# A change to a kernel

A Trainium2 kernel in raw Bass. Each change is traced through the code before it is run; then its result is given, and at the end why.

## The inputs

From the reference program:

~~~python
kernel_name = 'mk_adaln_attn_ffn_d1_seqx_r4_b869f1'
~~~

The reference program's inputs, by name, type and shape:

~~~text
x: float32 [32, 64, 256]
cond_256: float32 [32, 64]
L0_cond_rms_w: float32 [256]
L0_cond_wg_W: float32 [256, 8]
L0_cond_wg_b: float32 [8]
L0_cond_gg_W: float32 [64, 8]
L0_cond_gg_b: float32 [8]
L0_cond_W1: float32 [8, 256, 512]
L0_cond_b1: float32 [8, 512]
L0_cond_W2: float32 [8, 512, 512]
L0_cond_b2: float32 [8, 512]
L0_cond_W3: float32 [8, 512, 256]
L0_cond_b3: float32 [8, 256]
L0_attn_Wq: float32 [256, 1024]
L0_attn_bq: float32 [1024]
L0_attn_Wk: float32 [256, 1024]
L0_attn_bk: float32 [1024]
L0_attn_Wv: float32 [256, 1024]
L0_attn_bv: float32 [1024]
L0_attn_Wo: float32 [1024, 256]
L0_attn_bo: float32 [256]
L0_cond2_Wqkv: float32 [768, 256]
L0_cond2_bqkv: float32 [768]
L0_cond2_Wout: float32 [256, 256]
L0_cond2_bout: float32 [256]
L0_cond2_Wc1: float32 [256, 320]
L0_cond2_bc1: float32 [256]
L0_cond2_Wc2: float32 [16, 256]
L0_cond2_bc2: float32 [16]
L0_cond2_We1: float32 [256, 64]
L0_cond2_be1: float32 [256]
L0_cond2_We2: float32 [256, 256]
L0_cond2_be2: float32 [256]
L0_cond2_ln_g: float32 [256]
L0_cond2_ln_b: float32 [256]
L0_ffn_weight: float32 [256, 256]
L0_ffn_bias: float32 [256]
L0_ffn_delta_w: float32 [256, 8]
L0_ffn_delta_act: float32 [1]
~~~

## The kernel

This version passes the check below. Parts that the changes do not touch are left out, as marked.

~~~python
from contextlib import ExitStack
import numpy as np
import concourse.bass as bass
from concourse import mybir
F32 = mybir.dt.float32
BF16 = mybir.dt.bfloat16
I32 = mybir.dt.int32
ALU = mybir.AluOpType
ACT = mybir.ActivationFunctionType
X = mybir.AxisListType.X
P = 128
BATCH, SEQ, HID, COND = 32, 64, 256, 64
TOK = BATCH * SEQ
TT = TOK // P
KH = HID // P
EXP, MID, TOPK = 8, 512, 2
KM = MID // P
# ... lines 18 to 25 stand in the diff
LN2 = float(np.log(2.0))
FI = 0.3 * 0.7
RMS_EPS, LN_EPS, MOD_EPS = 1e-6, 1e-5, 1e-8
TINY, FP4_MAX = 1e-30, 6.0
# ... lines 30 to 37 stand in the diff
def offsets(fields):
    out, at = {}, 0
    for name, width in fields.items():
        out[name] = (at, at + width)
        at += width
    return out, at
def exists(t, n):
    return not isinstance(t, int) or 0 <= t < n
def later(t):
    return not isinstance(t, int) or t > 0
class Steps:
    def __init__(self, engine, sem, base=0):
        self.engine, self.sem, self.base, self.n = engine, sem, base, 0
# ... lines 51 to 54 left out
def build(nc, t_in, out):
    ctx = ExitStack()
    with ctx:
        sb = lambda name, shape, dt=F32: ctx.enter_context(nc.sbuf_tensor(name, shape, dt))
        sem = lambda name: ctx.enter_context(nc.semaphore(name))
# ... lines 60 to 64 left out
        wv = sb("wv", [P, KH, H1 * D1])
        wo = sb("wo", [P, C1, HID])
        col_off, col_n = offsets(COLS)
# ... lines 68 to 83 stand in the diff
        tile_expert = sb("tile_expert", [1, SLOT_TILES], I32)
        act_inv = sb("act_inv", [P, 2])
        maskb = sb("maskb", [P, TT * EXP], BF16)
# ... lines 87 to 89 left out
        h1_t = sb("h1_t", [P, KM, P])
        h2 = sb("h2", [P, MID])
        h2_t = sb("h2_t", [P, KM, P])
# ... lines 93 to 98 stand in the diff
            def __init__(self, at, end):
                self.at, self.end = at, end
            def __call__(self, *shape, parts=P):
# ... lines 102 to 112 left out
        x_t = r(KH, TOK)
# ... lines 114 to 139 left out
        setup_rows = r(set_n)
        we2 = r(KH, HID)
        f_hid = r(KH, BATCH)
# ... lines 143 to 184 stand in the diff
        w1_loaded = sem("w1_loaded")
        ffn_loaded = sem("ffn_loaded")
        consts_set = sem("consts_set")
        ident_set = sem("ident_set")
        mask_set = sem("mask_set")
# ... lines 190 to 207 left out
        falog_set = sem("falog_set")
        faexp_set = sem("faexp_set")
# ... lines 210 to 216 stand in the diff
        wqt_ps = sem("wqt_ps")
# ... lines 218 to 239 left out
        qk_set = sem("qk_set")
        v_ps = sem("v_ps")
        vb_set = sem("vb_set")
        v_set = sem("v_set")
        s1_ps = sem("s1_ps")
        exp1_set = sem("exp1_set")
        p1_set = sem("p1_set")
        pt1_ps = sem("pt1_ps")
        pt1_set = sem("pt1_set")
        ctx_ps = sem("ctx_ps")
        ctx_set = sem("ctx_set")
        o_ps = sem("o_ps")
        ob_set = sem("ob_set")
# ... lines 253 to 255 left out
        x1t_set = sem("x1t_set")
        qk2_ps = sem("qk2_ps")
        qk2_set = sem("qk2_set")
        v2_ps = sem("v2_ps")
# ... lines 260 to 266 stand in the diff
        u2_set = sem("u2_set")
        exp2_set = sem("exp2_set")
        p2_set = sem("p2_set")
        pt2_ps = sem("pt2_ps")
        pt2_set = sem("pt2_set")
        out2_ps = sem("out2_ps")
        out2_set = sem("out2_set")
# ... lines 274 to 276 left out
        xqt_set = sem("xqt_set")
        f_ps = sem("f_ps")
        fin_set = sem("fin_set")
# ... lines 280 to 287 left out
        hot_set = sem("hot_set")
# ... lines 289 to 303 stand in the diff
            sp.dma_start(w_delta, t_in["ffn_dw"].rearrange("(k p) n -> p k n", p=P)).then_inc(ffn_loaded, 16)
            def expert(e):
                at = e * E_SIZE
                for name, off, k, n in (("w1", W1_AT, KH, MID), ("w2", W2_AT, KM, MID), ("w3", W3_AT, KM, HID)):
                    sp.dma_start(arena[:, at + off:at + off + k * n].rearrange("p (k n) -> p k n", n=n),
                                 t_in[name][e].rearrange("(k p) n -> p k n", p=P)).then_inc(moe_loaded, 16)
            for e in range(EXP):
                if e == 0:
                    expert(e)
                    sp.dma_start(b3[:, :], t_in["b3"].to_broadcast([P, EXP * HID])).then_inc(b3_loaded, 16)
                    continue
                sp.wait_ge(moe_loaded, 48 * e)
# ... lines 316 to 324 left out
            for dst, name in ((wq2, "wq2"), (wk2, "wk2"), (wv2, "wv2"), (wc1, "wc1"), (wout2, "wout2")):
                sp.dma_start(dst, t_in[name].rearrange("(k p) n -> p k n", p=P)).then_inc(l2w_loaded, 16)
            sp.dma_start(x_in, t_in["x"][0:P, :]).then_inc(x_tile, 16)
            with sp.Fori(0, TT - 1) as t:
                sp.wait_ge(x1_set, t + 1)
                sp.dma_start(x_in, t_in["x"][bass.ds((t + 1) * P, P), :]).then_inc(x_tile, 16)
                sp.wait_ge(fin_set, t + 1)
                sp.dma_start(out[bass.ds(t * P, P), :], fin).then_inc(stored, 16)
            sp.wait_ge(fin_set, TT)
            sp.dma_start(out[(TT - 1) * P:TT * P, :], fin).then_inc(stored, 16)
            sp.wait_ge(stored, 16 * (TT + 1))
        @block.gpsimd
        def _(pool):
# ... lines 338 to 351 stand in the diff
                               pattern=[[1, P]], channel_multiplier=-1).then_inc(consts_set, 1)
            pool.wait_ge(consts_set, 9)
            for half in range(2):
                if half:
                    pool.wait_ge(mask_set, 1)
# ... lines 357 to 365 stand in the diff
                    pool.wait_ge(xt_ps, j)
                pool.indirect_dma_start(
# ... lines 368 to 375 stand in the diff
                if t:
                    pool.wait_ge(m_set, t)
                for c in range(TOPK):
                    pool.indirect_dma_start(
                        out=yg[:, c, :], out_offset=None, in_=expert_out,
                        in_offset=bass.IndirectOffsetOnAxis(ap=slot_of[:, c, t:t + 1], axis=0)).then_inc(y_gathered, 16)
        @block.tensor
        def _(pe):
            mm = pe.matmul
# ... lines 385 to 428 left out
            pe_tab = col("pe").rearrange("p (k n) -> p k n", k=KH)
            for k in range(KH):
# ... lines 431 to 442 stand in the diff
                    last = pe.transpose(ps[:, 5, k * HID + o * P:k * HID + (o + 1) * P], w_q[:, o, k * P:(k + 1) * P], ident[:, :])
# ... lines 444 to 451 left out
            def layer1(j):
# ... lines 453 to 455 left out
                at = e * E_SIZE + W1_AT
# ... lines 457 to 471 left out
            def layer3(j):
# ... lines 473 to 476 left out
                at = e * E_SIZE + W3_AT
# ... lines 478 to 498 left out
            for j in range(SLOT_TILES - 3, SLOT_TILES + 1):
# ... lines 500 to 521 stand in the diff
                            last = mm(ps[:, b, c * P:(c + 1) * P], wt[:, k, f:f + P], m_t[:, k, :],
# ... lines 523 to 643 stand in the diff
                if l2:
# ... lines 645 to 648 left out
                    l2_hidden(t - 1)
# ... lines 650 to 657 stand in the diff
                if ahead:
# ... lines 659 to 686 left out
        def _(act):
# ... lines 688 to 717 left out
            def relu(dst, b, bias, ready, done, j):
                e = act.value_load(tile_expert[0:1, bass.ds(j, 1)], min_val=0, max_val=EXP - 1)
                act.wait_ge(ready, j + 1)
                at = col_off[bias][0]
# ... lines 722 to 740 left out
            def l1_m(t):
                act.wait_ge(mt_ps, t + 1)
                act.copy(m_t, ps[:, 0, 0:KH * P].rearrange("p (k q) -> p k q", k=KH)).then_inc(mt_set, 1)
            def l1_q_or_k(t, dst, bias, at):
                for n in range(2):
# ... lines 746 to 766 stand in the diff
            def l1_x1t(t):
                act.wait_ge(x1t_ps, t + 1)
                act.copy(x1_t, ps[:, 2, 0:KH * P].rearrange("p (k q) -> p k q", k=KH)).then_inc(x1t_set, 1)
# ... lines 770 to 793 stand in the diff
                    l1_exp(t)
# ... lines 795 to 825 left out
        def _(dve):
# ... lines 827 to 932 left out
            ts(f_s[:, 2:3], f_s[:, 1:2], 1.0 / HID, LN_EPS, ALU.mult, ALU.add).then_inc(fvar_set, 1)
# ... lines 934 to 941 left out
            step(tt(f_a, f_a, srow("ln_g"), ALU.mult))
            tt(f_a, f_a, srow("ln_b"), ALU.add).then_inc(fp_set, 1)
# ... lines 944 to 963 stand in the diff
            two = lambda ap: ap.rearrange("p k n -> p (k n)")
# ... lines 965 to 968 left out
            dve.tensor_copy(wffn[:, :, :], ps[:, 5, :].rearrange("p (k o) -> p k o", k=KH)).then_inc(setup_done, 1)
            def copy_out(dst, b, ready, done, j):
                dve.wait_ge(ready, j + 1)
                dve.tensor_copy(dst[:, :], bank(b)).then_inc(done, 1)
# ... lines 973 to 988 left out
            with dve.Fori(2, SLOT_TILES - 3) as j:
# ... lines 990 to 1078 stand in the diff
                    l1_softmax(t, step)
# ... lines 1080 to 1090 stand in the diff
                    l1_ctx(t, step)
# ... lines 1092 to 1097 left out
                    l1_v(t + 1, step)
# ... lines 1099 to 1105 stand in the diff
                inner = Steps(dve, dve_step, step.n + LOOP_STEPS * (t - 2))
# ... lines 1107 to 1111 left out
def kernel(x, cond_256, L0_cond_rms_w, L0_cond_wg_W, L0_cond_wg_b, L0_cond_gg_W, L0_cond_gg_b, L0_cond_W1, L0_cond_b1,
# ... lines 1113 to 1118 left out
    a = np.asarray
    c = np.ascontiguousarray
# ... lines 1121 to 1142 stand in the diff
    aug = dict(
        cond=np.concatenate([a(cond_256).T, one, one]),
        gg=np.concatenate([a(L0_cond_gg_W), a(L0_cond_wg_b)[None], a(L0_cond_gg_b)[None]]),
        wc1=np.pad(np.concatenate([wc1[:, HID:].T, a(L0_cond2_bc1)[None]]), ((0, 1), (0, 0))),
        we1=np.pad(np.concatenate([a(L0_cond2_We1).T, a(L0_cond2_be1)[None]]), ((0, 1), (0, 0))))
    join = lambda d, fields, axis: c(np.concatenate([d[name] for name in fields], axis=axis))
# ... lines 1149 to 1160 stand in the diff
            for name, v in arrays.items()}
# ... lines 1162 to 1165 left out
~~~

## The check

Each version is built for the chip and then run in the instruction-level simulator with its race detector on. The run must end, and the outputs must be finite and agree with the reference within bounds. A version can fail by a data race, a semaphore race, a deadlock, NaN or inf, wrong values, a read of memory that it has not written, or a refusal by the build. The simulator fills memory that was never written with NaN and refuses most reads of bytes that still belong to an earlier tile. The race detector takes semaphore waits and drains, with what follows from them, as order. Queue order serves between TensorE's matmuls and transposes, except in the row-tile case below; on another engine it does not order a compute instruction's write after an earlier compute instruction's read, whatever the distance. It also counts as data races, when nothing orders them, two engines on one PSUM bank and 32-partition quadrant, reads included; two matmuls from different row tiles of one tiling mode into one bank and quadrant; and two Pool instructions in which different Q7 cores both read or both write the same 16 partitions, the cores being counted from each operand's start partition. A wait on an engine's compute instruction covers its earlier compute instructions. Most reads of SBUF or PSUM bytes last written under another tensor's name are refused, padding included.

## Change 1, to the kernel above

~~~diff
--- before.py
+++ after.py
@@ -18,8 +18,10 @@
 SLOT_TILES = -(-((TOPK * TOK + EXP * (P - 1)) // P) // 2) * 2
 H1, D1 = 16, 64
 C1 = H1 * D1 // P
-H2, D2, PAD2 = 16, 16, 32
-C2 = H2 * PAD2 // P
+H2, D2 = 16, 16
+C2 = H2 * D2 // P
+PAIR = 2 * D2
+HALF = H1 // 2
 GATE_PAD = 32
 BLK = 32
 NBLK = HID // BLK
@@ -30,8 +32,9 @@
 ROUND = 1.5 * 2.0 ** 22
 NEG = -3.0e38
 EXPONENT = 0x7F800000
-COLS = dict(rms=KH, wg=KH * EXP, b1=EXP * KM, b2=EXP * KM, bq=C1, bk=C1, bq2=C2, bk2=C2, wc2=KH * H2, pe=KH * SEQ)
-ROWS = dict(bv=H1 * D1, bo=HID, bv2=H2 * PAD2, bout=HID, bffn=HID, bc2=H2, delta=1)
+COLS = dict(rms=KH, wg=KH * EXP, b1=EXP * KM, b2=EXP * KM, bq=C1, bk=C1, bq2=C2, bk2=2 * C2, wc2=KH * H2, pe=KH * SEQ)
+ROWS = dict(bo=HID, bout=HID, bffn=HID, bc2=H2, delta=1)
+HALF_ROWS = dict(bv=HALF * D1, bv2=HALF * D2)
 SETUP_ROWS = dict(be2=HID, ln_g=HID, ln_b=HID)
 AUG = dict(cond=BATCH, gg=EXP, wc1=HID, we1=HID)
 AUG_K = COND + 2
@@ -68,16 +71,17 @@
         cols = sb("cols", [P, col_n])
         row_off, row_n = offsets(ROWS)
         rows = sb("rows", [P, row_n])
+        half_off, half_n = offsets(HALF_ROWS)
+        half_rows = sb("half_rows", [P, half_n])
         aug_off, aug_n = offsets(AUG)
         aug = sb("aug", [AUG_K, aug_n])
         b3 = sb("b3", [P, EXP * HID])
-        field_t = sb("field_t", [P, TT, P])
+        field_t = sb("field_t", [P, BATCH])
         wffn = sb("wffn", [P, KH, HID])
         ident = sb("ident", [P, P])
         before = sb("before", [P, P], BF16)
         ones = sb("ones", [P, P], BF16)
         causal = sb("causal", [P, SEQ])
-        blockd = sb("blockd", [P, P])
         weight_of = sb("weight_of", [P, TOPK, TT])
         slot_of = sb("slot_of", [P, TOPK, TT], I32)
         slot_tok = sb("slot_tok", [P, SLOT_TILES], I32)
@@ -93,6 +97,7 @@
         y = sb("y", [P, HID])
         col = lambda name: cols[:, col_off[name][0]:col_off[name][1]]
         row = lambda name: rows[:, row_off[name][0]:row_off[name][1]]
+        half_row = lambda name: half_rows[:, half_off[name][0]:half_off[name][1]]
         part = lambda name, k: aug[0:k, aug_off[name][0]:aug_off[name][1]]
         W1_AT, W2_AT, W3_AT, E_SIZE = 0, KH * MID, KH * MID + KM * MID, 4096
         class Region:
@@ -143,42 +148,44 @@
         f_a, f_b, f_c = (r(HID, parts=BATCH) for _ in range(3))
         f_s = r(8, parts=BATCH)
         f_t = r(KH, BATCH)
-        fa, fa_max = r(SEQ, parts=BATCH), r(4, parts=BATCH)
-        fa_col = r(TT)
+        fa, fa_max = r(P, parts=BATCH), r(4, parts=BATCH)
         lo_hot = r(TOPK * TT * P // 2).bitcast(BF16).rearrange("p (n q) -> p n q", q=P)
         hi_hot = r(TOPK * TT * SLOT_TILES // 2).bitcast(BF16).rearrange("p (n j) -> p n j", j=SLOT_TILES)
         hi_ids = r(TOPK * TT * SLOT_TILES).bitcast(BF16).rearrange("p (n h j) -> p n h j", h=2, j=SLOT_TILES)
-        field = x_t[:, 0, :].rearrange("p (i q) -> p i q", q=P)
         w_raw, w_delta = r(KH, HID), r(KH, NBLK)
         w_q, w_tmp, w_mag = (x_t[:, 1, n * 512:(n + 1) * 512].rearrange("p (k n) -> p k n", k=KH) for n in range(3))
         w_amax, w_scale, w_inv = r(KH, NBLK), r(KH, NBLK), r(KH, NBLK)
         srow = lambda name: setup_rows[0:BATCH, set_off[name][0]:set_off[name][1]]
         MOE_EARLY = SETUP_FROM
         r = Region(0, EXP * E_SIZE)
-        wq2, wk2, wv2 = (r(KH, H2 * PAD2) for _ in range(3))
+        wq2, wk2, wv2 = r(KH, HID), r(KH, 2 * HID), r(KH, HID)
         wc1 = r(KH, HID)
         wout2 = r(C2, HID)
         yg = r(TOPK, HID)
         m_rows, m_t = r(HID), r(KH, P)
-        q_t, k_t, v = r(C1, P), r(C1, P), r(H1 * D1)
-        e1 = r(H1, SEQ)
-        p1, pt1 = r(H1, P), r(H1, P)
+        q_t, k_t = r(C1, P), r(C1, P)
+        v = r(2, HALF * D1)
+        v2 = r(2 * HALF, PAIR).rearrange("p (s m) d -> p s m d", s=2)
+        e1, p1 = r(H1, SEQ), r(H1, SEQ)
+        pt1 = r(HALF, P)
         z1, r1 = r(H1), r(H1)
         ctx_t = r(C1, P)
         o_rows, x_in, x1, x1_bias, x1_t = r(HID), r(HID), r(HID), r(HID), r(KH, P)
-        q2_t, k2_t, v2 = r(C2, P), r(C2, P), r(H2 * PAD2)
+        q2_t, k2_t = r(C2, P), r(2 * C2, P)
         hc_t = r(KH, P)
         zc, ez, coh, mx2, z2, r2 = (r(H2) for _ in range(6))
-        u2 = r(H2, SEQ)
-        p2, pt2 = r(H2, P), r(H2, P)
+        u2, p2 = r(H2, SEQ), r(H2, SEQ)
+        pt2 = r(HALF, P)
         out2_t = r(C2, P)
         a_rows, q_tmp, q_mag, xq, fin = (r(HID) for _ in range(5))
         q_amax, q_scale, q_inv = (r(NBLK) for _ in range(3))
         xq_t = r(KH, P)
         ps = ctx.enter_context(nc.psum_tensor("ps", [P, 8, 512], F32))
         bank = lambda b, n=512, parts=P: ps[0:parts, b, 0:n]
-        s1_all = ps[:, 0:4, :].rearrange("p b (h k) -> p (b h) k", h=4)
-        s2_all = ps[:, 4:8, :].rearrange("p b (h k) -> p (b h) k", h=4)
+        two_banks = lambda b: (ps[:, b, :], ps[:, (b + 1) % 4 if b < 4 else b + 1, :])
+        slot = lambda banks, j: banks[j // 8][:, j % 8 * SEQ:(j % 8 + 1) * SEQ]
+        S1, T1, S2, T2 = two_banks(3), two_banks(1), two_banks(4), two_banks(6)
+        heads = lambda bank_: bank_.rearrange("p (h k) -> p h k", k=SEQ)
         xt_loaded = sem("xt_loaded")
         small_loaded = sem("small_loaded")
         moe_loaded = sem("moe_loaded")
@@ -210,7 +217,6 @@
         fa_set = sem("fa_set")
         fat_ps = sem("fat_ps")
         field_set = sem("field_set")
-        fieldt_ps = sem("fieldt_ps")
         tanh_set = sem("tanh_set")
         pow_set = sem("pow_set")
         wq_set = sem("wq_set")
@@ -260,7 +266,6 @@
         v2_set = sem("v2_set")
         hc_ps = sem("hc_ps")
         hc_set = sem("hc_set")
-        z_ps = sem("z_ps")
         z_set = sem("z_set")
         ez_set = sem("ez_set")
         s2_ps = sem("s2_ps")
@@ -289,15 +294,18 @@
         ids_ps = sem("ids_ps")
         ids_set = sem("ids_set")
         a_set = sem("a_set")
-        p_zeroed = sem("p_zeroed")
+        v2_zeroed = sem("v2_zeroed")
         block = ctx.enter_context(nc.Block())
-        SMALL = 3
+        SMALL = 5
         @block.sync
         def _(sp):
             sp.dma_start(cols[:, :], t_in["cols"]).then_inc(cols_loaded, 16)
             sp.dma_start(x_t, t_in["x_t"].rearrange("(k p) n -> p k n", p=P)).then_inc(xt_loaded, 16)
             sp.dma_start(aug[:, :], t_in["aug"]).then_inc(aug_loaded, 16)
             sp.dma_start(rows[:, :], t_in["rows"].to_broadcast([P, row_n])).then_inc(small_loaded, 16)
+            for half in range(2):
+                sp.dma_start(half_rows[half * SEQ:(half + 1) * SEQ, :],
+                             t_in["half_rows"][half:half + 1, :].to_broadcast([SEQ, half_n])).then_inc(small_loaded, 16)
             sp.dma_start(setup_rows, t_in["setup_rows"].to_broadcast([P, set_n])).then_inc(small_loaded, 16)
             sp.dma_start(we2, t_in["we2_t"].rearrange("(k p) n -> p k n", p=P)).then_inc(small_loaded, 16)
             sp.dma_start(w_raw, t_in["ffn_w"].rearrange("(k p) n -> p k n", p=P)).then_inc(ffn_loaded, 16)
@@ -338,14 +346,13 @@
             pool.memset(ident[:, :], 0.0).then_inc(ident_set, 1)
             pool.memset(causal[:, :], 1.0).then_inc(ident_set, 1)
             pool.memset(before[:, :], 1.0).then_inc(ident_set, 1)
-            pool.memset(blockd[:, :], 1.0).then_inc(ident_set, 1)
             pool.memset(ones[:, :], 1.0).then_inc(consts_set, 1)
             for table, pattern, cm in ((iota_m8, [[0, TT], [1, EXP]], 0), (tile_start, [[P, SLOT_TILES]], 0),
                                        (iota_lo, [[1, P]], 0), (iota_hi, [[1, SLOT_TILES]], 0),
                                        (iota_row, [[0, TOPK], [1, TT]], 0), (iota_p, [[0, 1]], 1)):
                 pool.iota(table, pattern=pattern, base=-EXP if table is iota_m8 else 0, channel_multiplier=cm,
                           allow_small_or_imprecise_dtypes=True).then_inc(consts_set, 1)
-            pool.wait_ge(ident_set, 4)
+            pool.wait_ge(ident_set, 3)
             pool.affine_select(out=ident[:, :], in_=ident[:, :], compare_op=ALU.not_equal, fill=1.0, base=0,
                                pattern=[[-1, P]], channel_multiplier=1).then_inc(consts_set, 1)
             pool.affine_select(out=before[:, :], in_=before[:, :], compare_op=ALU.is_gt, fill=0.0, base=0,
@@ -357,9 +364,7 @@
                 part_ = causal[half * SEQ:(half + 1) * SEQ, :]
                 pool.affine_select(out=part_, in_=part_, compare_op=ALU.is_ge, fill=0.0, base=0,
                                    pattern=[[-1, SEQ]], channel_multiplier=1).then_inc(mask_set, 1)
-            pool.memset(blockd[SEQ:P, 0:SEQ], 0.0).then_inc(mask_set, 1)
-            pool.memset(blockd[0:SEQ, SEQ:P], 0.0).then_inc(mask_set, 1)
-            pool.wait_ge(mask_set, 4)
+            pool.wait_ge(mask_set, 2)
             pool.wait_ge(ids_set, 1)
             for j in range(SLOT_TILES):
                 if j:
@@ -368,8 +373,7 @@
                     out=xg[:, :], out_offset=None, in_=t_in["x"],
                     in_offset=bass.IndirectOffsetOnAxis(ap=slot_tok[:, j:j + 1], axis=0)).then_inc(x_gathered, 16)
             pool.wait_ge(y_ps, SLOT_TILES)
-            pool.memset(p1, 0.0).then_inc(p_zeroed, 1)
-            pool.memset(p2, 0.0).then_inc(p_zeroed, 1)
+            pool.memset(v2, 0.0).then_inc(v2_zeroed, 1)
             pool.memset(fin, 0.0).then_inc(stored, 16)
             pool.wait_ge(y_stored, 16 * SLOT_TILES)
             for t in range(TT):
@@ -431,12 +435,7 @@
                 last = mm(ps[0:BATCH, 7, 0:SEQ], f_t[:, k, :], pe_tab[:, k, :], start=k == 0, stop=k == KH - 1)
             last.then_inc(falog_ps, 1)
             pe.wait_ge(fa_set, 1)
-            pe.transpose(ps[0:SEQ, 4, 0:BATCH], fa, ident[0:BATCH, 0:BATCH]).then_inc(fat_ps, 1)
-            pe.wait_ge(field_set, 1)
-            pe.wait_ge(ids_set, 1)
-            for i in range(TT):
-                last = pe.transpose(ps[:, i // 4, (i % 4) * P:(i % 4 + 1) * P], field[:, i, :], ident[:, :])
-            last.then_inc(fieldt_ps, 1)
+            pe.transpose(ps[:, 4, 0:BATCH], fa, ident[0:BATCH, 0:BATCH]).then_inc(fat_ps, 1)
             pe.wait_ge(wq_set, 1)
             for o in range(KH):
                 for k in range(KH):
@@ -500,22 +499,22 @@
                 expert_step(j)
             pe.wait_ge(w1_loaded, 16 * 4)
             pe.wait_ge(y_set, SLOT_TILES)
+            L2_SLOT = {(g, odd): 4 * (g % 2) + 2 * (g // 2) + odd for g in range(4) for odd in range(2)}
+            def halves():
+                return [(s, slice(s * SEQ, (s + 1) * SEQ)) for s in range(2)]
+            def take_wait(b):
+                mm(ps[:, b, 0:1], ones[:, :], ones[:, 0:1], start=True, stop=True)
             def l1_turn_m(t):
                 pe.wait_ge(m_set, t + 1)
-                if later(t):
-                    pe.wait_ge(pt1_set, 4 * t - 3)
                 for k in range(KH):
                     last = pe.transpose(ps[:, 0, k * P:(k + 1) * P], m_rows[:, k * P:(k + 1) * P], ident[:, :])
                 last.then_inc(mt_ps, 1)
             def l1_q_or_k(t, wt):
-                for n in range(2):
-                    b = 1 + n
+                for n, b in enumerate((3, 0)):
                     if wt is wk:
                         pe.wait_ge(qk_set, 4 * t + n + 1)
                     elif n == 0:
                         pe.wait_ge(mt_set, t + 1)
-                        if later(t):
-                            pe.wait_ge(pt1_set, 4 * t - 1)
                     for c in range(4):
                         f = (n * 4 + c) * P
                         for k in range(KH):
@@ -523,121 +522,138 @@
                                       start=k == 0, stop=k == KH - 1)
                     last.then_inc(qk_ps, 1)
             def l1_v(t):
-                for n in range(2):
-                    if n:
-                        pe.wait_ge(qk_set, 4 * t + 3)
+                for (s, q), b in zip(halves(), (3, 0)):
+                    pe.wait_ge(qk_set, 4 * t + 3 + s)
                     for k in range(KH):
-                        last = mm(bank(n), m_t[:, k, :], wv[:, k, n * 512:(n + 1) * 512], start=k == 0, stop=k == KH - 1)
+                        for r in range(2):
+                            last = mm(ps[r * SEQ:(r + 1) * SEQ, b, :], m_t[:, k, q], wv[:, k, r * 512:(r + 1) * 512],
+                                      start=k == 0, stop=k == KH - 1, tile_position=(0, r * SEQ))
                     last.then_inc(v_ps, 1)
             def l1_scores(t):
                 pe.wait_ge(qk_set, 4 * t + 4)
                 pe.wait_ge(vb_set, 2 * t + 2)
-                if later(t):
-                    pe.wait_ge(x1t_set, t)
-                for j in range(H1):
-                    rows_ = slice(j // 8 * D1, (j // 8 + 1) * D1)
-                    last = mm(s1_all[:, j, :], q_t[rows_, j % 8, :], k_t[rows_, j % 8, :], start=True, stop=True)
+                take_wait(3)
+                for g in range(2):
+                    rows_ = slice(g * D1, (g + 1) * D1)
+                    for cm in range(4):
+                        for r in range(2):
+                            c = 4 * r + cm
+                            for s, q in halves():
+                                last = mm(slot(S1, 8 * g + 2 * cm + r)[q, :], q_t[rows_, c, q], k_t[rows_, c, q],
+                                          start=True, stop=True, tile_position=(g * D1, s * SEQ))
                 last.then_inc(s1_ps, 1)
+            def turn_p(p, banks, done):
+                for m in range(HALF):
+                    last = pe.transpose(banks[m // 4][:, m % 4 * P:(m % 4 + 1) * P],
+                                        p[:, 2 * m:2 * m + 2, :], ident[:, :])
+                    if m % 4 == 3:
+                        last.then_inc(done, 1)
             def l1_turn_p(t):
                 pe.wait_ge(p1_set, t + 1)
-                for j in range(H1):
-                    last = pe.transpose(s1_all[:, j, :], p1[:, j, :], ident[:, :])
-                    if j % 4 == 3:
-                        last.then_inc(pt1_ps, 1)
+                if later(t):
+                    pe.wait_ge(ob_set, t)
+                    pe.wait_ge(x1t_set, t)
+                turn_p(p1, T1, pt1_ps)
             def l1_context(t):
-                pe.wait_ge(pt1_set, 4 * t + 4)
+                pe.wait_ge(pt1_set, 2 * t + 2)
                 pe.wait_ge(v_set, t + 1)
-                for c in range(C1):
-                    for h in range(2):
-                        last = mm(ps[h * D1:(h + 1) * D1, 3 if c < 4 else 0, c % 4 * P:(c % 4 + 1) * P],
-                                  v[:, (2 * c + h) * D1:(2 * c + h + 1) * D1], pt1[:, h * C1 + c, :],
-                                  start=True, stop=True, tile_position=(0, h * D1))
-                    if c == 3:
-                        last.then_inc(ctx_ps, 1)
-                last.then_inc(ctx_ps, 1)
+                take_wait(1)
+                for r in range(2):
+                    rows_ = slice(r * SEQ, (r + 1) * SEQ)
+                    for cm in range(4):
+                        for s, q in halves():
+                            for g in range(2):
+                                at, h = cm * P + s * SEQ, 2 * cm + g
+                                last = mm(ps[g * D1:(g + 1) * D1, 1 + r, at:at + SEQ], v[rows_, s, h * D1:(h + 1) * D1],
+                                          pt1[rows_, 4 * g + cm, q], start=True, stop=True, tile_position=(r * SEQ, g * D1))
+                    last.then_inc(ctx_ps, 1)
             def l1_out(t):
                 pe.wait_ge(ctx_set, 2 * t + 2)
                 for c in range(C1):
-                    last = mm(bank(3, HID), ctx_t[:, c, :], wo[:, c, :], start=c == 0, stop=c == C1 - 1)
+                    last = mm(bank(1, HID), ctx_t[:, c, :], wo[:, c, :], start=c == 0, stop=c == C1 - 1)
                 last.then_inc(o_ps, 1)
             def l1_turn_x1(t):
                 pe.wait_ge(x1_set, t + 1)
-                if exists(t + 1, TT):
-                    pe.wait_ge(qk_set, 4 * t + 8)
                 for k in range(KH):
                     last = pe.transpose(ps[:, 2, k * P:(k + 1) * P], x1[:, k * P:(k + 1) * P], ident[:, :])
                 last.then_inc(x1t_ps, 1)
             def l2_qk(t):
                 pe.wait_ge(x1t_set, t + 1)
-                for b, wt in ((4, wq2), (5, wk2)):
-                    if b == 5 and later(t):
-                        pe.wait_ge(a_set, t)
-                    for c in range(C2):
+                for b, wt, chunks in ((4, wq2, C2), (5, wk2, 2 * C2)):
+                    for c in range(chunks):
                         for k in range(KH):
                             last = mm(ps[:, b, c * P:(c + 1) * P], wt[:, k, c * P:(c + 1) * P], x1_t[:, k, :],
                                       start=k == 0, stop=k == KH - 1)
                     last.then_inc(qk2_ps, 1)
             def l2_hidden(t):
+                if later(t):
+                    pe.wait_ge(a_set, t)
                 for c in range(KH):
-                    dst = ps[:, 7, c * P:(c + 1) * P]
+                    dst = ps[:, 6, c * P:(c + 1) * P]
                     for k in range(KH):
                         mm(dst, wc1[:, k, c * P:(c + 1) * P], x1_t[:, k, :], start=k == 0, stop=False)
                     last = mm(dst, part("wc1", AUG_K)[:, c * P:(c + 1) * P],
                               part("cond", AUG_K)[:, bass.ds(2 * t, 2)].unsqueeze(2).to_broadcast([AUG_K, 2, SEQ]),
                               start=False, stop=True)
                 last.then_inc(hc_ps, 1)
-            def l2_v(t):
-                if later(t):
-                    pe.wait_ge(xqt_set, t)
-                for k in range(KH):
-                    last = mm(bank(6), x1_t[:, k, :], wv2[:, k, :], start=k == 0, stop=k == KH - 1)
-                last.then_inc(v2_ps, 1)
-            def l2_coherence(t):
-                pe.wait_ge(qk2_set, 2 * t + 2)
+            def l2_coherence_v(t):
                 pe.wait_ge(hc_set, t + 1)
                 wc2 = col("wc2").rearrange("p (k n) -> p k n", k=KH)
                 for k in range(KH):
-                    last = mm(bank(5, H2), hc_t[:, k, :], wc2[:, k, :], start=k == 0, stop=k == KH - 1)
-                last.then_inc(z_ps, 1)
+                    mm(ps[:, 6, HID:HID + H2], hc_t[:, k, :], wc2[:, k, :], start=k == 0, stop=k == KH - 1)
+                for s, q in halves():
+                    for k in range(KH):
+                        for r in range(2):
+                            last = mm(ps[r * SEQ:(r + 1) * SEQ, 6, s * P:(s + 1) * P], x1_t[:, k, q],
+                                      wv2[:, k, r * P:(r + 1) * P], start=k == 0, stop=k == KH - 1,
+                                      tile_position=(0, r * SEQ))
+                last.then_inc(v2_ps, 1)
             def l2_scores(t):
-                if later(t):
-                    pe.wait_ge(fin_set, t)
-                pe.wait_ge(v2_set, t + 1)
-                pe.wait_ge(z_set, t + 1)
-                for j in range(H2):
-                    rows_ = slice(j // 4 * PAD2, (j // 4 + 1) * PAD2)
-                    last = mm(s2_all[:, j, :], q2_t[rows_, j % 4, :], k2_t[rows_, j % 4, :], start=True, stop=True,
-                              tile_position=(j // 4 * PAD2, 0))
+                pe.wait_ge(qk2_set, 2 * t + 2)
+                take_wait(4)
+                for g in range(4):
+                    if g == 2:
+                        take_wait(4)
+                    rows_ = slice(g * PAIR, (g + 1) * PAIR)
+                    for odd in range(2):
+                        for r in range(2):
+                            for s, q in halves():
+                                last = mm(slot(S2, L2_SLOT[g, odd] * 2 + r)[q, :], q2_t[rows_, r, q],
+                                          k2_t[rows_, odd * C2 + r, q], start=True, stop=True,
+                                          tile_position=(g * PAIR, s * SEQ))
                 last.then_inc(s2_ps, 1)
             def l2_turn_p(t):
                 pe.wait_ge(p2_set, t + 1)
-                for j in range(H2):
-                    last = pe.transpose(s2_all[:, j, :], p2[:, j, :], ident[:, :])
-                    if j % 4 == 3:
-                        last.then_inc(pt2_ps, 1)
+                pe.wait_ge(v2_set, t + 1)
+                if later(t):
+                    pe.wait_ge(fin_set, t)
+                turn_p(p2, T2, pt2_ps)
             def l2_context(t):
-                pe.wait_ge(pt2_set, 4 * t + 4)
-                for j in range(H2):
-                    c, g = j // 4, j % 4
-                    last = mm(ps[g * PAD2:(g + 1) * PAD2, 4, c * P:(c + 1) * P], v2[:, (4 * c + g) * PAD2:(4 * c + g + 1) * PAD2],
-                              pt2[:, g * 4 + c, :], start=True, stop=True, tile_position=(0, g * PAD2))
+                pe.wait_ge(pt2_set, 2 * t + 2)
+                take_wait(4)
+                for r in range(2):
+                    rows_ = slice(r * SEQ, (r + 1) * SEQ)
+                    for s, q in halves():
+                        for odd in range(2):
+                            for g in range(4):
+                                last = mm(ps[g * PAIR:(g + 1) * PAIR, 4 + r, s * SEQ:(s + 1) * SEQ], v2[rows_, s, 2 * g + odd, :],
+                                          pt2[rows_, L2_SLOT[g, odd], q], start=odd == 0, stop=odd == 1,
+                                          tile_position=(r * SEQ, g * PAIR))
                 last.then_inc(out2_ps, 1)
             def l2_out(t):
                 pe.wait_ge(out2_set, t + 1)
                 for c in range(C2):
-                    last = mm(bank(5, HID), out2_t[:, c, :], wout2[:, c, :], start=c == 0, stop=c == C2 - 1)
+                    last = mm(bank(6, HID), out2_t[:, c, :], wout2[:, c, :], start=c == 0, stop=c == C2 - 1)
                 last.then_inc(a_ps, 1)
             def l2_turn_q(t):
                 pe.wait_ge(xq_set, t + 1)
                 for k in range(KH):
-                    last = pe.transpose(ps[:, 6, k * P:(k + 1) * P], xq[:, k * P:(k + 1) * P], ident[:, :])
+                    last = pe.transpose(ps[:, 7, k * P:(k + 1) * P], xq[:, k * P:(k + 1) * P], ident[:, :])
                 last.then_inc(xqt_ps, 1)
             def l2_ffn(t):
                 pe.wait_ge(xqt_set, t + 1)
-                if exists(t + 1, TT):
-                    pe.wait_ge(qk2_set, 2 * t + 3)
                 for k in range(KH):
-                    last = mm(bank(4, HID), xq_t[:, k, :], wffn[:, k, :], start=k == 0, stop=k == KH - 1)
+                    last = mm(bank(7, HID), xq_t[:, k, :], wffn[:, k, :], start=k == 0, stop=k == KH - 1)
                 last.then_inc(f_ps, 1)
             def token_step(t):
                 l1, ahead, l2, end = exists(t, TT), exists(t + 1, TT), exists(t - 1, TT), exists(t - 2, TT)
@@ -650,8 +666,7 @@
                 if end:
                     l2_ffn(t - 2)
                 if l2:
-                    l2_v(t - 1)
-                    l2_coherence(t - 1)
+                    l2_coherence_v(t - 1)
                     l2_scores(t - 1)
                 if l1:
                     l1_turn_p(t)
@@ -746,21 +761,19 @@
                     act.wait_ge(qk_ps, 4 * t + at + n + 1)
                     for c in range(4):
                         cc = n * 4 + c
-                        last = f(dst[:, cc, :], ps[:, 1 + n, c * P:(c + 1) * P], ACT.Tanh, bias=col(bias)[:, cc:cc + 1])
+                        last = f(dst[:, cc, :], ps[:, (3, 0)[n], c * P:(c + 1) * P], ACT.Tanh, bias=col(bias)[:, cc:cc + 1])
                     last.then_inc(qk_set, 1)
             def l1_v(t):
                 act.wait_ge(vb_set, 2 * t + 2)
                 f(v, v, ACT.Tanh).then_inc(v_set, 1)
             def l1_exp(t):
                 act.wait_ge(s1_ps, t + 1)
-                for half in range(2):
-                    q = slice(half * SEQ, (half + 1) * SEQ)
-                    last = f(e1[q, :, :], s1_all[q, :, q], ACT.Exp, scale=D1 ** -0.5)
-                    last.then_inc(exp1_set, 1)
+                for n in range(2):
+                    f(e1[:, 8 * n:8 * n + 8, :], heads(S1[n]), ACT.Exp, scale=D1 ** -0.5).then_inc(exp1_set, 1)
             def l1_pt(t):
-                for b in range(4):
-                    act.wait_ge(pt1_ps, 4 * t + b + 1)
-                    act.copy(pt1[:, 4 * b:4 * b + 4, :], ps[:, b, :].rearrange("p (h q) -> p h q", h=4)).then_inc(pt1_set, 1)
+                for n in range(2):
+                    act.wait_ge(pt1_ps, 2 * t + n + 1)
+                    act.copy(pt1[:, 4 * n:4 * n + 4, :], T1[n].rearrange("p (m q) -> p m q", m=4)).then_inc(pt1_set, 1)
             def l1_tanh_o(t):
                 act.wait_ge(ob_set, t + 1)
                 f(o_rows, o_rows, ACT.Tanh).then_inc(o_set, 1)
@@ -770,24 +783,26 @@
             def l2_qk(t):
                 for n, (dst, b, bias) in enumerate(((q2_t, 4, "bq2"), (k2_t, 5, "bk2"))):
                     act.wait_ge(qk2_ps, 2 * t + n + 1)
-                    for c in range(C2):
+                    for c in range(dst.shape[1]):
                         last = f(dst[:, c, :], ps[:, b, c * P:(c + 1) * P], ACT.Identity, bias=col(bias)[:, c:c + 1])
                     last.then_inc(qk2_set, 1)
             def l2_hc(t):
                 act.wait_ge(hc_ps, t + 1)
-                f(hc_t, ps[:, 7, 0:KH * P].rearrange("p (k q) -> p k q", k=KH), ACT.Tanh).then_inc(hc_set, 1)
+                f(hc_t, ps[:, 6, 0:KH * P].rearrange("p (k q) -> p k q", k=KH), ACT.Tanh).then_inc(hc_set, 1)
             def l2_ez(t):
                 act.wait_ge(z_set, t + 1)
                 f(ez, zc, ACT.Exp, scale=-1.0).then_inc(ez_set, 1)
             def l2_exp(t):
-                act.wait_ge(u2_set, t + 1)
-                f(u2, u2, ACT.Exp, scale=D2 ** -0.5).then_inc(exp2_set, 1)
+                for n in range(2):
+                    act.wait_ge(u2_set, 2 * t + n + 1)
+                    h = slice(8 * n, 8 * n + 8)
+                    f(u2[:, h, :], u2[:, h, :], ACT.Exp, scale=D2 ** -0.5).then_inc(exp2_set, 1)
             def l2_out2(t):
                 act.wait_ge(out2_ps, t + 1)
-                act.copy(out2_t, ps[:, 4, :].rearrange("p (c q) -> p c q", c=C2)).then_inc(out2_set, 1)
+                act.copy(out2_t, ps[:, 4:4 + C2, 0:P]).then_inc(out2_set, 1)
             def l2_xqt(t):
                 act.wait_ge(xqt_ps, t + 1)
-                act.copy(xq_t, ps[:, 6, 0:KH * P].rearrange("p (k q) -> p k q", k=KH)).then_inc(xqt_set, 1)
+                act.copy(xq_t, ps[:, 7, 0:KH * P].rearrange("p (k q) -> p k q", k=KH)).then_inc(xqt_set, 1)
             def token_step(t):
                 l1, ahead, l2, end = exists(t, TT), exists(t + 1, TT), exists(t - 1, TT), exists(t - 2, TT)
                 if l1:
@@ -944,20 +959,17 @@
             dve.wait_ge(ft_ps, 1)
             dve.tensor_copy(f_t, ps[:, 6, 0:KH * BATCH].rearrange("p (k b) -> p k b", k=KH)).then_inc(ft_set, 1)
             dve.wait_ge(falog_ps, 1)
+            both = lambda: fa.rearrange("b (h k) -> b h k", h=2)
             step(red(fa_max[:, 0:1], ps[0:BATCH, 7, 0:SEQ], X, ALU.max))
-            ts(fa, ps[0:BATCH, 7, 0:SEQ], fa_max[:, 0:1], None, ALU.subtract).then_inc(falog_set, 1)
+            ts(both(), ps[0:BATCH, 7:8, 0:SEQ].to_broadcast([BATCH, 2, SEQ]), fa_max[:, 0:1], None, ALU.subtract
+               ).then_inc(falog_set, 1)
             dve.wait_ge(faexp_set, 1)
-            step(red(fa_max[:, 1:2], fa, X, ALU.add))
+            step(red(fa_max[:, 1:2], fa[:, 0:SEQ], X, ALU.add))
             step(dve.reciprocal(fa_max[:, 2:3], fa_max[:, 1:2]))
             ts(fa, fa, fa_max[:, 2:3], FI, ALU.mult, ALU.mult).then_inc(fa_set, 1)
             dve.wait_ge(fat_ps, 1)
-            fa_t = ps[0:SEQ, 4, 0:BATCH].rearrange("p (i b) -> p b i", b=2)
-            step(dve.tensor_copy(fa_col[0:SEQ, :], fa_t[:, 0, :]))
-            step(dve.tensor_copy(fa_col[SEQ:P, :], fa_t[:, 1, :]))
-            dve.wait_ge(mask_set, 4)
-            tt(field, blockd[:, :].unsqueeze(1).to_broadcast([P, TT, P]), bc(fa_col, P), ALU.mult).then_inc(field_set, 1)
-            dve.wait_ge(fieldt_ps, 1)
-            step(dve.tensor_copy(field_t[:, :, :], s1_all))
+            dve.tensor_copy(field_t[:, :], ps[:, 4, 0:BATCH]).then_inc(field_set, 1)
+            dve.wait_ge(mask_set, 2)
             dve.wait_ge(ffn_loaded, 32)
             dve.wait_ge(pow_set, 2)
             step(dve.tensor_copy(w_delta, w_scale))
@@ -990,89 +1002,84 @@
                 expert_step(j)
             for j in range(SLOT_TILES - 3, SLOT_TILES + 1):
                 expert_step(j)
-            LOOP_STEPS = 27
+            LOOP_STEPS = 26
             def l1_mix(t, step):
                 dve.wait_ge(y_gathered, 16 * TOPK * (t + 1))
                 step(ts(m_rows, yg[:, 0, :], weight_of[:, 0, bass.ds(t, 1)], None, ALU.mult))
                 stt(m_rows, yg[:, 1, :], weight_of[:, 1, bass.ds(t, 1)], m_rows, ALU.mult, ALU.add).then_inc(m_set, 1)
             def l1_v(t, step):
+                for s, b in enumerate((3, 0)):
+                    dve.wait_ge(v_ps, 2 * t + s + 1)
+                    tt(v[:, s, :], bank(b), half_row("bv"), ALU.add).then_inc(vb_set, 1)
+            def l1_softmax(t, step):
                 for n in range(2):
-                    dve.wait_ge(v_ps, 2 * t + n + 1)
-                    tt(v[:, n * 512:(n + 1) * 512], bank(n), row("bv")[:, n * 512:(n + 1) * 512], ALU.add).then_inc(vb_set, 1)
-            def l1_softmax(t, step):
-                dve.wait_ge(exp1_set, 2 * t + 2)
-                step(tt(e1, e1, causal[:, :].unsqueeze(1).to_broadcast([P, H1, SEQ]), ALU.mult))
+                    dve.wait_ge(exp1_set, 2 * t + n + 1)
+                    h = slice(8 * n, 8 * n + 8)
+                    step(tt(e1[:, h, :], e1[:, h, :], causal[:, :].unsqueeze(1).to_broadcast([P, 8, SEQ]), ALU.mult))
                 step(red(z1, e1, X, ALU.add))
                 step(dve.reciprocal(r1, z1))
-                for half in range(2):
-                    q = slice(half * SEQ, (half + 1) * SEQ)
-                    last = tt(p1[q, :, q], e1[q, :, :], bc(r1[q, :], SEQ), ALU.mult)
-                    if half == 0:
-                        step(last)
-                last.then_inc(p1_set, 1)
+                tt(p1, e1, bc(r1, SEQ), ALU.mult).then_inc(p1_set, 1)
             def l1_ctx(t, step):
-                for n, b in enumerate((3, 0)):
+                for n in range(2):
                     dve.wait_ge(ctx_ps, 2 * t + n + 1)
-                    dve.tensor_copy(ctx_t[:, 4 * n:4 * n + 4, :], ps[:, b, :].rearrange("p (c q) -> p c q", c=4)).then_inc(ctx_set, 1)
+                    dve.tensor_copy(ctx_t[:, 4 * n:4 * n + 4, :], ps[:, 1 + n, :].rearrange("p (c q) -> p c q", c=4)
+                                    ).then_inc(ctx_set, 1)
             def l1_bias_o(t, step):
                 dve.wait_ge(o_ps, t + 1)
-                tt(o_rows, bank(3, HID), row("bo"), ALU.add).then_inc(ob_set, 1)
+                tt(o_rows, bank(1, HID), row("bo"), ALU.add).then_inc(ob_set, 1)
             def l1_residual(t, step):
                 dve.wait_ge(o_set, t + 1)
                 dve.wait_ge(x_tile, 16 * (t + 1))
                 if later(t):
                     dve.wait_ge(x1t_ps, t)
                 tt(x1, x_in, o_rows, ALU.add).then_inc(x1_set, 1)
-            def l2_v(t, step):
+            def l2_z_v(t, step):
                 dve.wait_ge(v2_ps, t + 1)
-                tt(v2, bank(6), row("bv2"), ALU.add).then_inc(v2_set, 1)
+                tt(zc, ps[:, 6, HID:HID + H2], row("bc2"), ALU.add).then_inc(z_set, 1)
+                for s in range(2):
+                    dst = v2[:, s, :, :].rearrange("p (g o) (w d) -> p g (o w) d", o=2, w=2)[:, :, 0::3, :]
+                    src = lambda ap: ap.rearrange("p (g o d) -> p g o d", o=2, d=D2)
+                    last = tt(dst, src(ps[:, 6, s * P:(s + 1) * P]), src(half_row("bv2")), ALU.add)
+                    if s == 0:
+                        step(last)
+                last.then_inc(v2_set, 1)
                 if later(t):
                     dve.wait_ge(fin_set, t)
                 step(tt(x1_bias, x1, row("bffn"), ALU.add))
-            def l2_z(t, step):
-                dve.wait_ge(z_ps, t + 1)
-                tt(zc, bank(5, H2), row("bc2"), ALU.add).then_inc(z_set, 1)
             def l2_shift(t, step):
                 dve.wait_ge(s2_ps, t + 1)
-                for half in range(2):
-                    q = slice(half * SEQ, (half + 1) * SEQ)
-                    step(red(mx2[q, :], s2_all[q, :, q], X, ALU.max))
-                for half in range(2):
-                    q = slice(half * SEQ, (half + 1) * SEQ)
-                    last = tt(u2[q, :, :], s2_all[q, :, q], bc(mx2[q, :], SEQ), ALU.subtract)
-                    if half == 0:
-                        step(last)
-                last.then_inc(u2_set, 1)
+                for n in range(2):
+                    step(red(mx2[:, 8 * n:8 * n + 8], heads(S2[n]), X, ALU.max))
+                for n in range(2):
+                    h = slice(8 * n, 8 * n + 8)
+                    tt(u2[:, h, :], heads(S2[n]), bc(mx2[:, h], SEQ), ALU.subtract).then_inc(u2_set, 1)
             def l2_softmax(t, step):
                 dve.wait_ge(ez_set, t + 1)
                 step(ts(coh, ez, 1.0, None, ALU.add))
                 step(dve.reciprocal(coh, coh))
-                dve.wait_ge(exp2_set, t + 1)
+                dve.wait_ge(exp2_set, 2 * t + 2)
                 step(red(z2, u2, X, ALU.add))
                 step(stt(r2, coh, MOD_EPS, z2, ALU.add, ALU.mult))
                 step(dve.reciprocal(r2, r2))
                 step(stt(r2, coh, 1.0 - FI, r2, ALU.mult, ALU.mult))
-                for half in range(2):
-                    q = slice(half * SEQ, (half + 1) * SEQ)
-                    last = tt(p2[q, :, q], u2[q, :, :], bc(r2[q, :], SEQ), ALU.mult)
-                    if half == 0:
-                        step(last)
-                last.then_inc(p2_set, 1)
+                tt(p2, u2, bc(r2, SEQ), ALU.mult).then_inc(p2_set, 1)
             def l2_field(t, step):
-                for b in range(4):
-                    dve.wait_ge(pt2_ps, 4 * t + b + 1)
-                    tt(pt2[:, 4 * b:4 * b + 4, :], ps[:, 4 + b, :].rearrange("p (h q) -> p h q", h=4),
-                       field_t[:, bass.ds(t, 1), :].to_broadcast([P, 4, P]), ALU.add).then_inc(pt2_set, 1)
+                share = field_t[:, bass.ds(2 * t, 2)].unsqueeze(1).unsqueeze(3).to_broadcast([P, 4, 2, SEQ])
+                by_seq = lambda ap: ap.rearrange("p m (s q) -> p m s q", s=2)
+                for n in range(2):
+                    dve.wait_ge(pt2_ps, 2 * t + n + 1)
+                    tt(by_seq(pt2[:, 4 * n:4 * n + 4, :]), by_seq(T2[n].rearrange("p (m q) -> p m q", m=4)), share, ALU.add
+                       ).then_inc(pt2_set, 1)
             def l2_quantise(t, step):
                 dve.wait_ge(a_ps, t + 1)
-                tt(a_rows, bank(5, HID), row("bout"), ALU.add).then_inc(a_set, 1)
+                tt(a_rows, bank(6, HID), row("bout"), ALU.add).then_inc(a_set, 1)
                 dve.wait_ge(a_set, t + 1)
                 quantise(step, a_rows, xq, q_tmp, q_mag, q_amax, q_scale, q_inv, act_inv[:, 0:1], act_inv[:, 1:2], NBLK
                          ).then_inc(xq_set, 1)
             def l2_result(t, step):
                 dve.wait_ge(f_ps, t + 1)
                 dve.wait_ge(stored, 16 * (t + 1))
-                tt(fin, bank(4, HID), x1_bias, ALU.add).then_inc(fin_set, 1)
+                tt(fin, bank(7, HID), x1_bias, ALU.add).then_inc(fin_set, 1)
             def token_step(t, step):
                 l1, ahead, l2, end = exists(t, TT), exists(t + 1, TT), exists(t - 1, TT), exists(t - 2, TT)
                 if l1:
@@ -1080,11 +1087,10 @@
                 if end:
                     l2_result(t - 2, step)
                 if l2:
-                    l2_v(t - 1, step)
+                    l2_z_v(t - 1, step)
                 if ahead:
                     l1_mix(t + 1, step)
                 if l2:
-                    l2_z(t - 1, step)
                     l2_shift(t - 1, step)
                     l2_softmax(t - 1, step)
                 if l1:
@@ -1099,7 +1105,7 @@
                 if l2:
                     l2_quantise(t - 1, step)
             token_step(-1, step)
-            dve.wait_ge(p_zeroed, 2)
+            dve.wait_ge(v2_zeroed, 1)
             token_step(0, step)
             token_step(1, step)
             with dve.Fori(2, TT - 1) as t:
@@ -1121,22 +1127,28 @@
     x2 = a(x).reshape(TOK, HID)
     chunks = lambda v, k: a(v).reshape(k, P).T
     krows = lambda m, k: a(m).reshape(k, P, -1).transpose(1, 0, 2).reshape(P, -1)
-    pad_heads = lambda m: np.pad(a(m).reshape(-1, H2, D2), ((0, 0), (0, 0), (0, PAD2 - D2))).reshape(-1, H2 * PAD2)
-    order = [4 * (j % 4) + j // 4 for j in range(H2)]
+    order = [HALF * (j % 2) + j // 2 for j in range(H2)]
     pos = np.arange(SEQ, dtype=np.float32)
     inv = np.float32(10000.0) ** np.repeat(np.arange(0, HID, 2, dtype=np.float32) / np.float32(HID), 2)
     pe = np.sin(pos[:, None] / inv[None, :]).astype(np.float32)
     wqkv = a(L0_cond2_Wqkv).reshape(3, HID, HID)
     bqkv = a(L0_cond2_bqkv).reshape(3, HID)
+    def split_pairs(m):
+        heads = a(m).reshape(-1, H2 // 2, 2, D2)
+        parts = [np.zeros_like(heads), np.zeros_like(heads)]
+        for odd in range(2):
+            parts[odd][:, :, odd] = heads[:, :, odd]
+        return np.concatenate([v.reshape(-1, HID) for v in parts], axis=1)
     cols = dict(
         rms=chunks(L0_cond_rms_w, KH), wg=krows(L0_cond_wg_W, KH),
         b1=a(L0_cond_b1).reshape(EXP, KM, P).transpose(2, 0, 1).reshape(P, -1),
         b2=a(L0_cond_b2).reshape(EXP, KM, P).transpose(2, 0, 1).reshape(P, -1),
         bq=chunks(L0_attn_bq, C1), bk=chunks(L0_attn_bk, C1),
-        bq2=chunks(pad_heads(bqkv[0:1]), C2), bk2=chunks(pad_heads(bqkv[1:2]), C2),
+        bq2=chunks(bqkv[0], C2), bk2=chunks(split_pairs(bqkv[1]), 2 * C2),
         wc2=krows(a(L0_cond2_Wc2).T[:, order], KH), pe=krows(pe.T, KH))
-    rows = dict(bv=a(L0_attn_bv), bo=a(L0_attn_bo), bv2=pad_heads(bqkv[2:3])[0], bout=a(L0_cond2_bout),
+    rows = dict(bo=a(L0_attn_bo), bout=a(L0_cond2_bout),
                 bffn=a(L0_ffn_bias), bc2=a(L0_cond2_bc2)[order], delta=a(L0_ffn_delta_act))
+    half_rows = dict(bv=a(L0_attn_bv).reshape(2, -1), bv2=bqkv[2].reshape(2, -1))
     setup_rows = dict(be2=a(L0_cond2_be2), ln_g=a(L0_cond2_ln_g), ln_b=a(L0_cond2_ln_b))
     one = np.ones((1, BATCH), np.float32)
     wc1 = a(L0_cond2_Wc1)
@@ -1149,12 +1161,12 @@
     arrays = {
         "x": c(x2), "x_t": c(x2.T),
         "cols": join(cols, COLS, 1), "aug": join(aug, AUG, 1),
-        "rows": join(rows, ROWS, 0)[None], "setup_rows": join(setup_rows, SETUP_ROWS, 0)[None],
+        "rows": join(rows, ROWS, 0)[None], "half_rows": join(half_rows, HALF_ROWS, 1), "setup_rows": join(setup_rows, SETUP_ROWS, 0)[None],
         "we2_t": c(a(L0_cond2_We2).T), "ffn_w": c(a(L0_ffn_weight)), "ffn_dw": c(a(L0_ffn_delta_w).reshape(HID, NBLK)),
         "w1": c(a(L0_cond_W1)), "w2": c(a(L0_cond_W2)), "w3": c(a(L0_cond_W3)), "b3": c(a(L0_cond_b3).reshape(1, -1)),
         "wq": c(a(L0_attn_Wq)), "wk": c(a(L0_attn_Wk)), "wv": c(a(L0_attn_Wv)), "wo": c(a(L0_attn_Wo)),
-        "wq2": c(pad_heads(wqkv[0].T)), "wk2": c(pad_heads(wqkv[1].T)), "wv2": c(pad_heads(wqkv[2].T)),
-        "wc1": c(wc1[:, :HID].T), "wout2": c(pad_heads(a(L0_cond2_Wout)).T),
+        "wq2": c(wqkv[0].T), "wk2": c(split_pairs(wqkv[1].T)), "wv2": c(wqkv[2].T),
+        "wc1": c(wc1[:, :HID].T), "wout2": c(a(L0_cond2_Wout).T),
     }
     nc = bacc.Bacc("TRN2", target_bir_lowering=False, num_devices=1)
     t_in = {name: nc.dram_tensor(f"in_{name}", v.shape, mybir.dt.from_np(v.dtype), kind="ExternalInput").ap()
~~~

### Trace

1. The hunks in order.
 - Constants: `PAD2` goes, C2 = 256//128 = 2, PAIR = 32, HALF = 8.
 - `COLS`/`ROWS`: `bk2` has 4 columns; `bv` and `bv2` move to `half_rows`.
 - `field_t` becomes [P, 32]; `blockd` goes.
 - Regions: `fa` is 128 wide; `v`, `v2`, `p1`, `p2`, `pt1`, `pt2`, `q2_t` are reshaped. S1 is banks 3,0; T1 1,2; S2 4,5; T2 6,7.
 - Semaphores: `fieldt_ps` and `z_ps` go, `p_zeroed` becomes `v2_zeroed`, SMALL = 5.
 - Pool: `ident_set` 3, `mask_set` 2, memset of `v2`.
 - PE: field transposes go; tiled v, scores and context arrive, with `take_wait`.
 - ACT and DVE: matching reads, LOOP_STEPS 26.
 - Host: `order`, `split_pairs`, unpadded weights.

2. Setup counts. `small_loaded` gets rows, two halves, setup_rows and we2: 5 = SMALL. `ident_set` has three memsets. `consts_set` is ones, six iotas, ident, before: 9. `mask_set` gets 2. `half_rows` is (2, 512+128), matching 8·64 and 8·16. These agree.

3. LOOP_STEPS. The old body: mix 1, softmax 4, l2_v 1, shift 3, l2_softmax 7, so 16, leaving 11 for the quantiser (27). The new body: 1 + 4 + 2 (`l2_z_v`) + 2 + 6 = 15, plus 11 = 26. The constant is right.

4. Layer 1 data. `l1_v` puts heads 8r..8r+7 on partitions r·64, sequence s in bank 3 or 0. Scores: chunk c = 4r+cm, rows g, so head 8r+2cm+g in slot 8g+2cm+r. The transpose of slots 2m, 2m+1 gives `pt1[r*64+key, m=4g+cm, query]`. Context uses `v[rows_, s, (2cm+g)]` with `pt1[rows_, 4*g+cm, q]`: the same head. Output lands at bank 1+r, column cm·128+s·64, partitions g·64, which is chunk 4r+cm of `ctx_t`. Correct.

5. Could row tiles of layer 1 meet in one bank? Scores: g=0 has slots 0..7 (bank 3), g=1 has 8..15 (bank 0). Context: r=0 bank 1, r=1 bank 2. `take_wait(3)` and `take_wait(1)` come before any result, and column 0 is rewritten by the first two matmuls. No conflict.

6. Banks 0 and 3 across trips. `l1_turn_m` lost its `pt1_set` wait. The old wait, for t+1, was 4t+1, an ACT copy that needs `l1_turn_p(t)` first, so in a build without deadlock turn_m(t+1) stands behind it. `l1_turn_p(t)` waits `p1_set`, hence both exp reads of S1. Then q uses bank 3, q's second half bank 0 after `mt_set`, k after `qk_set` 4t+1 and 4t+2, v after 4t+3 and 4t+4, scores after `vb_set` 2t+2. At t=2 these are 9, 10, 11, 12 and 6. Ordered.

7. Banks 1 and 2: turn_p waits `ob_set` t and `x1t_set` t; context waits `pt1_set` 2t+2; out and turn_x1 follow `ctx_set` 2t+2. `pt1_ps` fires at m=3 and m=7, two per trip. Closed.

8. Banks 4 to 7. `l2_qk(t)` follows `l2_out(t-1)`, since the old `a_set` wait there needed that; `l2_out` waited `out2_set`, the last reader of 4 and 5. Bank 6: hidden waits `a_set`, v waits `hc_set`, turn_p waits `v2_set`, out follows `pt2_set`. Bank 7: turn_p waits `fin_set` t, turn_q follows `pt2_set`, ffn follows `xqt_set`. DVE runs `l2_result` before `l2_z_v`, so the `fin_set` wait has its increment ahead. No race or cycle shows.

9. SBUF reuse. DVE writes `p2` after `s2_ps` t+1, which covers PE's turn_p of the trip before; `p1` likewise through `exp1_set` and `s1_ps`. `mx2` is rewritten after `exp2_set`, which followed the subtractions. The zeros of `v2` come from Pool; DVE waits `v2_zeroed` before trip 0 and raises `v2_set` later, so PE sees them. Slice `0::3` of (o w) picks (0,0) and (1,1), the data halves of each pair.

10. Layer 2 scores. L2_SLOT(g, odd) = 4(g%2)+2(g//2)+odd: g=0 gives 0,1; g=2 gives 2,3; g=1 gives 4,5; g=3 gives 6,7. With `*2 + r`, g=0 holds slots 0..3 and g=2 slots 4..7, both bank 4; g=1 and g=3 share bank 5. Row tiles 0 and 64 thus share a bank and quadrants, which the Trainium skill's PSUM page forbids at the same time. The full-array `take_wait(4)` at g == 2 stands between them, so the collision is avoided.

11. What does that second `take_wait(4)` write? It runs `mm(ps[:, b, 0:1], ones[:, :], ones[:, 0:1], start=True, stop=True)`, giving 128.0 on all 128 partitions of bank 4, column 0. For g=0, odd=0, r=0 the slot is 0: `banks[0][:, 0:64]`, already written for both sequences. Column 0 is key 0 of that slot. Does a later matmul restore it? g=2 writes slots 4..7, columns 256..511; g=1 and g=3 write bank 5. Nothing does. By the PSUM page a `first_mm` matmul overwrites its named elements.

12. Following it: `l2_shift` takes the maximum over slot 0, now probably 128, and subtracts. With scale 16^-0.5 = 0.25, a key scoring near 0 gets exp(-32). Head 0 then attends to key 0 alone, for every query of every tile, at weight 0.79. This is finite but wrong, and passes through `wout2` and the FP4 quantiser into the output.

13. The field. Old: `field[p, i, q]` held `fa_col[p]`, and its transpose gave `field_t[m, i, n]` = fa[n] in the block. Added to `pt2[key, query]`, the share went by query. New: `field_t[:, ds(2t, 2)]` is broadcast over q, so `share` varies with the partition, the key. The sum changes from fa[query] to fa[key], unless fa is nearly uniform. A second difference.

14. Coherence order: slot 2L+r holds head 8r+2g+odd; L=2 is g=2, head 8r+4, while `order` gives 8r+2. The gate enters as coh/(coh+1e-8), about 1, so this barely moves values.

15. Operands: the by-sequence add has three free dims [4, 2, 64]; `split_pairs` gives 256+256 columns with chunks odd·2+r as read. l2_context opens and closes the (g, s) group in one quadrant before the next s. These close.

16. No race, deadlock or unwritten read is found. The forecast is wrong values, certain in the code on every schedule: first the 128.0 over slot 0's key 0, then the field by key instead of query. The only doubt is how loosely the bounds treat one head in sixteen and the 0.21 field share.

Verdict before the run: it gives wrong values (chance of passing: 14 in 100).

### Result

The version failed with a data race.

~~~text
PsumBankConflict: PSUM bank conflict (core 0): PE WRITE(ps) and the earlier PE WRITE(ps) both use PSUM bank 4, partitions 0-31, and nothing orders them: the earlier instruction is PE instruction #1112 and engine PE is only synchronized with PE instructions through #1094. PSUM collision: two Tensor Engine matmuls from different row tiles (stationary operands at SBUF partitions 0 and 64, tiling mode 32x64) write the same PSUM bank quadrant (partitions 0-63 and 0-63) without ordering. The PE array runs different row tiles of one tiling mode concurrently; on trn2 this is NRT error 1004 (PSUM_COLLISION) at 4 or more fp32 columns per matmul and silently wrong sums at 1-2 columns.
Prior Instruction I-1573 :  PE Matmult out=[dt.float32@ps_set+2240:[[4096, 64], [1, 64]]] in=[dt.float32@arena_set+13728:[[32768, 32], [1, 64]], dt.float32@arena_set+13216:[[32768, 32], [1, 64]]] start_tensor_calc=True stop_tensor_calc=True tile_size=(32, 64) tile_position=(0, 0) 
Current Instruction I-1584 :  PE Matmult out=[dt.float32@ps_set+2304:[[4096, 64], [1, 64]]] in=[dt.float32@arena_set+2110496:[[32768, 32], [1, 64]], dt.float32@arena_set+2110240:[[32768, 32], [1, 64]]] start_tensor_calc=True stop_tensor_calc=True tile_size=(32, 64) tile_position=(64, 0) 
~~~

## Why change 1 failed

Another version passed the same check. Against the failing version (the hunks that bear on the fault; 8 others are left out):

~~~diff
--- before.py
+++ after.py
@@ -268,6 +271,7 @@
         hc_set = sem("hc_set")
         z_set = sem("z_set")
         ez_set = sem("ez_set")
+        s2_part = sem("s2_part")
         s2_ps = sem("s2_ps")
         u2_set = sem("u2_set")
         exp2_set = sem("exp2_set")
@@ -612,15 +618,18 @@
                 pe.wait_ge(qk2_set, 2 * t + 2)
                 take_wait(4)
                 for g in range(4):
-                    if g == 2:
-                        take_wait(4)
+                    if g >= 2:
+                        pe.wait_ge(s2_part, 2 * t + g - 1)
+                        take_wait(2)
                     rows_ = slice(g * PAIR, (g + 1) * PAIR)
                     for odd in range(2):
                         for r in range(2):
                             for s, q in halves():
-                                last = mm(slot(S2, L2_SLOT[g, odd] * 2 + r)[q, :], q2_t[rows_, r, q],
+                                last = mm(slot(S2, l2_slot(g, odd, r))[q, :], q2_t[rows_, r, q],
                                           k2_t[rows_, odd * C2 + r, q], start=True, stop=True,
                                           tile_position=(g * PAIR, s * SEQ))
+                    if g < 2:
+                        last.then_inc(s2_part, 1)
                 last.then_inc(s2_ps, 1)
             def l2_turn_p(t):
                 pe.wait_ge(p2_set, t + 1)
@@ -1064,11 +1074,10 @@
                 step(stt(r2, coh, 1.0 - FI, r2, ALU.mult, ALU.mult))
                 tt(p2, u2, bc(r2, SEQ), ALU.mult).then_inc(p2_set, 1)
             def l2_field(t, step):
-                share = field_t[:, bass.ds(2 * t, 2)].unsqueeze(1).unsqueeze(3).to_broadcast([P, 4, 2, SEQ])
-                by_seq = lambda ap: ap.rearrange("p m (s q) -> p m s q", s=2)
+                share = field_t[:, bass.ds(t, 1), :].to_broadcast([P, 4, P])
                 for n in range(2):
                     dve.wait_ge(pt2_ps, 2 * t + n + 1)
-                    tt(by_seq(pt2[:, 4 * n:4 * n + 4, :]), by_seq(T2[n].rearrange("p (m q) -> p m q", m=4)), share, ALU.add
+                    tt(pt2[:, 4 * n:4 * n + 4, :], T2[n].rearrange("p (m q) -> p m q", m=4), share, ALU.add
                        ).then_inc(pt2_set, 1)
             def l2_quantise(t, step):
                 dve.wait_ge(a_ps, t + 1)
@@ -1127,7 +1136,8 @@
     x2 = a(x).reshape(TOK, HID)
     chunks = lambda v, k: a(v).reshape(k, P).T
     krows = lambda m, k: a(m).reshape(k, P, -1).transpose(1, 0, 2).reshape(P, -1)
-    order = [HALF * (j % 2) + j // 2 for j in range(H2)]
+    slots = {l2_slot(g, odd, r): HALF * r + 2 * g + odd for g in range(4) for odd in range(2) for r in range(2)}
+    order = [slots[j] for j in range(H2)]
     pos = np.arange(SEQ, dtype=np.float32)
     inv = np.float32(10000.0) ** np.repeat(np.arange(0, HID, 2, dtype=np.float32) / np.float32(HID), 2)
     pe = np.sin(pos[:, None] / inv[None, :]).astype(np.float32)
~~~

`l2_scores` puts four 32-row groups into two banks. By `L2_SLOT`, g=0 fills slots 0 to 3 and g=2 slots 4 to 7, all in bank 4. The pair shows it: `ps_set+2240` is bank 4 (from 2048), column 192, slot 3, sequence 0, row tile 0. `ps_set+2304` is column 256, slot 4, row tile 64. Both write partitions 0-63.

After I-1573 come one more g=0 matmul, eight of g=1, the `take_wait(4)` and then I-1584, exactly eleven ids on. No semaphore wait stands among them. The stated check decides: queue order does not serve across row tiles of one tiling mode in one bank and quadrant, and the message applies it despite the intervening full-array matmul. In the earlier kernel `j // 4` chose both row tile and bank, so each row tile had its own bank.

The repair increments `s2_part` on the last matmul of g=0 and of g=1, and waits `2 * t + g - 1` before g=2 and g=3. A wait on that completion covers the group's earlier matmuls, so it is a cure.

The Trainium skill's PSUM page makes concurrent row tiles in one bank a real collision. It does not settle whether the full-array matmul would have kept these apart on a chip; not run.

The trace in hindsight. Step 10 found the exact pair of row tiles in bank 4 and closed it with "The full-array `take_wait(4)` at g == 2 stands between them, so the collision is avoided." It assumed that `mm(ps[:, b, 0:1], ones[:, :], ones[:, 0:1], ...)` orders its neighbours. That helper contains no `wait_ge`, and at g == 2 none precedes it, while the check says that queue order fails across row tiles of one tiling mode in one bank and quadrant. Step 16's "No race" fell with it, and so did step 8's "No race or cycle shows", which spoke for banks 4 to 7 but tested only reuse between phases. g=1 and g=3 in bank 5 have the same shape; step 10 named their sharing and did not test it separately.

The faults of steps 11 to 14 follow from the code, though the failing version's run reached no comparison. The passing version has none of them: `take_wait(2)` no longer writes over slot 0, `share` takes `field_t[:, bass.ds(t, 1), :]` and so varies by query, and `order` is built from the same `l2_slot` that places the scores (its definition is not printed), whereas in the failing version slot 4 held head 4 and `order` gave 2.

To carry over. When a change packs matmuls from different row tiles of one tiling mode into one PSUM bank and quadrant, look for a semaphore wait on the first group's completion or an explicit drain before the second group; an interposed full-array matmul without such a wait or drain is not order for this checker.
